# A change to a kernel

A Trainium2 kernel in raw Bass. Each change is traced through the code before it is run; then its result is given, and at the end why.

## The inputs

From the reference program:

~~~python
kernel_name = 'mk_vit_tower_cls_d1_tok_img1024_r4_28602a'
~~~

The reference program's inputs, by name, type and shape:

~~~text
x: float32 [8, 512, 256, 4]
cls_tok: float32 [1, 1, 256]
L0_tok_weight: float32 [256, 4]
L0_tok_weighted_sum: float32 [256, 256]
L0_attn_WQ: float32 [256, 256]
L0_attn_WK: float32 [256, 256]
L0_attn_WV: float32 [256, 256]
L0_attn_WO: float32 [256, 256]
L0_ffn_router_w: float32 [256, 8]
L0_ffn_router_b: float32 [8]
L0_ffn_w1: float32 [8, 256, 64]
L0_ffn_w2: float32 [8, 64, 1024]
L0_ffn_lin2_w: float32 [1024, 256]
L0_ffn_lin2_b: float32 [256]
~~~

## The kernel

This version passes the check below. Parts that the changes do not touch are left out, as marked.

~~~python
from contextlib import ExitStack
import concourse.bass as bass
from concourse import mybir
ALU = mybir.AluOpType
ACT = mybir.ActivationFunctionType
AX_X = mybir.AxisListType.X
F32 = mybir.dt.float32
F32R = mybir.dt.float32r
BF16 = mybir.dt.bfloat16
P = 128
B, S, IN, DD = 8, 512, 256, 4
D, NH, DK = 256, 16, 16
NE, RK, F = 8, 64, 1024
NT = S // P
KX = IN * DD // P
HT = D // P
NC = NE * RK // P
NF = F // P
# ... lines 19 to 34 left out
def tok_uses(t):
    return [("xt", t, 0), ("xt", t, 1), ("tok", t)]
UP_USES = [("zt1", 0), ("zt1", 1), ("qk", 0)]
def tail_uses(new, tiles):
    def filler(*uses):
        return list(uses) if new else []
    out = filler(("qk", 1)) + ([("bt", 3)] if tiles == NT else [])
    out += filler(("qk", 2)) + [("att", 0), ("att", 1)] + filler(("qk", 3))
    out += [("wo", t) for t in range(0, tiles, 2)]
# ... lines 44 to 52 stand in the diff
        elif new:
            out += [("zt1", 0), ("zt1", 1)]
        if q:
            out.append(("bt", q - 1))
        if new and q + 2 < NT:
            out += tok_uses(q + 2)[0:2]
    return out + ([("qk", 0)] if new else [])
W2_USES = [("w2", f) for f in range(NF)]
PRO_ORDER = (
    [("ws", 0), ("ws", 1), ("wt",), ("wrep",)] + [("wtok", k) for k in range(KX)]
    + [("czt", 0), ("czt", 1), ("ck",), ("cv",)]
    + [u for t in range(NT) for u in tok_uses(t)] + UP_USES + tail_uses(True, 1)
# ... lines 65 to 69 left out
OFFSET = {"pro": {u: n for n, u in enumerate(PRO_ORDER)},
          "body": {u: n + len(PRO_ORDER) for n, u in enumerate(BODY_ORDER)},
          "last": {u: n + len(PRO_ORDER) for n, u in enumerate(LAST_ORDER)},
          "end": {u: n + len(PRO_ORDER) + len(LAST_ORDER) - BODY_USES for n, u in enumerate(W2_USES)}}
def wait(eng, sem, value):
    if isinstance(value, int) and value <= 0:
        return
    eng.wait_ge(sem, value)
def first(b):
    return isinstance(b, int) and b == 0
def brought_up(nb):
    return ("pro", 0) if first(nb) else ("body", nb - 1)
def tail_of(b):
    if isinstance(b, int):
        return ("pro", 0) if b == 0 else ("body", b - 1) if b < B else ("last", B - 1)
    return ("body", b - 1)
# ... lines 86 to 88 left out
class Steps:
    def __init__(self, eng, sem):
        self.eng, self.sem, self.base, self.n = eng, sem, 0, 0
    def __call__(self, ins):
        self.n += 1
        ins.then_inc(self.sem, 1)
        self.eng.wait_ge(self.sem, self.base + self.n)
# ... lines 96 to 101 left out
def build(nc, x, cls_tok, weight, wsum, WQ, WK, WV, WO, rw, rb, w1, w2, lw, lb, out):
    ctx = ExitStack()
    with ctx:
        def sb(name, shape, dt=F32):
            return ctx.enter_context(nc.sbuf_tensor(name, shape, dt))
        def sem(name):
            return ctx.enter_context(nc.semaphore(name))
        def overlay(*layouts):
            out = []
            for layout in layouts:
                with ExitStack() as own:
                    keep = ctx if layout is layouts[-1] else own
                    out += [keep.enter_context(nc.sbuf_tensor(name, shape, dt)) for name, shape, dt in layout]
            return out
        bank = [ctx.enter_context(nc.psum_tensor(f"bank{i}", [P, 512], F32)) for i in range(8)]
        scratch = nc.dram_tensor("qk_parts", (3, 4 * P, S), BF16, kind="Internal").ap()
        ident = sb("ident", [P, P])
        identb = sb("identb", [P, P], BF16)
        maskq = sb("maskq", [P, P], BF16)
        maskk = sb("maskk", [P, P], BF16)
        headmask = sb("headmask", [P, HT, NH])
# ... lines 123 to 129 stand in the diff
        rw_sb = sb("rw_sb", [P, HT, NE])
        rb_sb = sb("rb_sb", [P, NE])
        w1_sb = sb("w1_sb", [P, HT, NE * RK])
        w2_hi, w2_lo = sb("w2_hi", [P, NC, F], F32R), sb("w2_lo", [P, NC, F], F32R)
        lw_hi, lw_lo = sb("lw_hi", [P, NF, D], F32R), sb("lw_lo", [P, NF, D], F32R)
        bias = sb("bias", [P, D])
# ... lines 136 to 148 stand in the diff
        mv = sb("mv", [P, 3, NT])
        veps = sb("veps", [P, NT])
        shift = sb("shift", [P, NT])
        rstd = sb("rstd", [P, NT])
        w2_in, lw_in, qs, ks = overlay([("w2_in", [P, NC, F], F32), ("lw_in", [P, NF, D], F32)],
                                       [("qs", [P, NH, S], BF16), ("ks", [P, NH, S], BF16)])
        va = sb("va", [P, NT, NH, 2 * DK])
        cs = sb("cs", [P, NT, NH])
        top = sb("top", [P, NT, NH])
        mhl = sb("mhl", [P, NT, 2 * NH], BF16)
        msum = sb("msum", [P, NT, NH])
# ... lines 160 to 166 stand in the diff
             ("wrep", [P, D], F32),
             ("spread4", [DD, P], F32),
             ("w_sb", [P, HT, DD], F32), ("wT", [DD, D], F32)],
            [("g", [P, 2, S], F32), ("g_hi", [P, 2, S], F32R), ("g_lo", [P, 2, S], F32R)],
            [("ot", [P, 2, S], F32), ("at", [P, NT, D], F32), ("qT", [P, HT, S], F32)])
        num = sb("num", [P, NT, 4, DK + 1])
        rden = sb("rden", [P, NT, 4])
        lgT = sb("lgT", [P, S])
        lg = sb("lg", [P, 2, NT, NE])
        lmax = sb("lmax", [P, NT])
        lsum = sb("lsum", [P, NT])
        cmp1 = sb("cmp1", [P, NT, NE, NE])
# ... lines 179 to 185 stand in the diff
        d_full = [sem(f"d_full{i}") for i in range(SLOTS)]
        d_free = [sem(f"d_free{i}") for i in range(SLOTS)]
        tok_w, attn_w, cls_in, ffn_in, ffn_w, last_bias = (
            sem(n) for n in ("tok_w", "attn_w", "cls_in", "ffn_in", "ffn_w", "last_bias"))
        x_full = [sem(f"x_full{i}") for i in range(2)]
        consts = sem("consts")
        dve_step = sem("dve_step")
        identb_ready, stack_set, va_set = sem("identb_ready"), sem("stack_set"), sem("va_set")
        kblk_ready, vcls_ready = sem("kblk_ready"), sem("vcls_ready")
        hc_ready = sem("hc_ready")
        var_ready, rstd_ready = sem("var_ready"), sem("rstd_ready")
        z_ready = sem("z_ready")
        shift_ready, z_late_ready = sem("shift_ready"), sem("z_late_ready")
        first_ready, second_ready, third_ready = sem("first_ready"), sem("second_ready"), sem("third_ready")
        scr_w, scr_r = sem("scr_w"), sem("scr_r")
        mhl_ready, cs_ready, pcls_ready, ocls_ready = (
            sem(n) for n in ("mhl_ready", "cs_ready", "pcls_ready", "ocls_ready"))
        qs_max = sem("qs_max")
# ... lines 204 to 210 stand in the diff
        lexp = sem("lexp")
        g_used = sem("g_used")
        lin_full, out_ready, out_stored = sem("lin_full"), sem("out_ready"), sem("out_stored")
        def d_at(part, name, b):
            n = OFFSET[part][name]
            i, k = n % SLOTS, n // SLOTS
            return bank[5 + i], d_full[i], d_free[i], k if part == "pro" else b * (BODY_USES // SLOTS) + k
        def s_at(n, b):
# ... lines 219 to 221 left out
            return bank[i], s_full[i], s_free[i], b * (S_USES // SLOTS) + k
        def written(eng, part, name, b):
            ps, full, free, k = d_at(part, name, b)
            eng.wait_ge(full, k + 1)
            return ps, free
        def taken(eng, part, name, b):
            ps, full, free, k = d_at(part, name, b)
            eng.wait_ge(free, k + 1)
# ... lines 230 to 236 left out
        def w1_at(part, t, b):
            if part == "pro" or t == NT - 1:
                return d_at(part, ("w1", t), b)
            return s_at(t, B) if part == "last" else s_at(S_W1 + t, b + 1)
        block = ctx.enter_context(nc.Block())
        @block.sync
        def _(sp):
            def load_x(b, t):
# ... lines 245 to 251 stand in the diff
                for p, ready in enumerate((first_ready, second_ready, third_ready)):
                    sp.wait_ge(ready, 4 * b + 4)
                    sp.dma_start(scratch[p].rearrange("(a r) t -> r a t", r=P), parts[:, p, :, :]).then_inc(scr_w, 16)
                if first(b):
                    sp.wait_ge(ffn_split, 1)
                else:
                    scored(sp, S_USES - 1, b - 1)
                sp.wait_ge(scr_w, 3 * 16 * b + 48)
                for j in range(len(Q_PART)):
                    rows = slice(DK * j, DK * j + DK)
                    q_part = scratch[Q_PART[j]][0:2 * P].rearrange("(h d) t -> d h t", d=DK)
                    k_part = scratch[K_PART[j]][2 * P:4 * P].rearrange("(h d) t -> d h t", d=DK)
                    sp.dma_start(qs[rows, :, :], q_part).then_inc(scr_r, 16)
# ... lines 265 to 271 stand in the diff
            load_x(0, 0)
            load_x(0, 1)
            sp.dma_start(wq[:, :, 0:D], WQ.rearrange("(k p) n -> p k n", p=P)).then_inc(attn_w, 16)
            sp.dma_start(wq[:, :, D:2 * D], WK.rearrange("(k p) n -> p k n", p=P)).then_inc(attn_w, 16)
            sp.dma_start(wv[:, :, :], WV.rearrange("(k p) n -> p k n", p=P)).then_inc(attn_w, 16)
            sp.dma_start(wo[:, :, :], WO.rearrange("(k p) n -> p k n", p=P)).then_inc(attn_w, 16)
            sp.dma_start(rw_sb[:, :, :], rw.rearrange("(k p) n -> p k n", p=P)).then_inc(ffn_in, 16)
            sp.dma_start(rb_sb[:, :], rb.rearrange("(a n) -> a n", a=1).broadcast_to([P, NE])).then_inc(ffn_in, 16)
            for k in range(HT):
                sp.dma_start(w1_sb[:, k, :].rearrange("p (e r) -> p e r", r=RK),
                             w1[:, k * P:(k + 1) * P, :].rearrange("e p r -> p e r")).then_inc(ffn_in, 16)
            sp.dma_start(bias[:, :], lb.rearrange("(a n) -> a n", a=1).broadcast_to([P, D])).then_inc(last_bias, 16)
            load_x(0, 2)
            load_x(0, 3)
            sp.dma_start(w2_in[:, :, :], w2.rearrange("e r f -> (e r) f").rearrange("(c p) f -> p c f", p=P)).then_inc(ffn_w, 16)
            sp.dma_start(lw_in[:, :, :], lw.rearrange("(c p) n -> p c n", p=P)).then_inc(ffn_w, 16)
            stack(0)
            def turn(b, new=True):
                if new:
                    load_x(b + 1, 0)
# ... lines 292 to 298 stand in the diff
                    load_x(b + 1, 2)
                    load_x(b + 1, 3)
                    stack(b + 1)
            turn(0)
            with sp.Fori(1, B - 1) as b:
                turn(b)
            turn(B - 1, False)
            store(B - 1)
            sp.wait_ge(out_stored, 16 * (B + 1))
        @block.gpsimd
        def _(pool):
            G = nc.gpsimd
            step = Steps(pool, consts)
            step(G.memset(ident[:, :], 0.0))
            step(G.affine_select(out=ident[:, :], in_=ident[:, :], compare_op=ALU.not_equal, fill=1.0, base=0,
                            pattern=[[-1, P]], channel_multiplier=1))
            step(G.memset(minus_half[:, :], -0.5))
            step(G.memset(spread[:, :, :], 1.0))
            step(G.memset(spread4[:, :], 0.0))
            step(G.affine_select(out=spread[:, :, :], in_=spread[:, :, :], compare_op=ALU.is_ge, fill=0.0, base=0,
                                 pattern=[[P, 4], [1, P]], channel_multiplier=-4))
            step(G.affine_select(out=spread[:, :, :], in_=spread[:, :, :], compare_op=ALU.is_ge, fill=0.0, base=3,
                            pattern=[[-P, 4], [-1, P]], channel_multiplier=4))
            by_d = spread4[:, :].rearrange("d (i k) -> d i k", k=DD)
            step(G.affine_select(out=by_d, in_=by_d, compare_op=ALU.not_equal, fill=1.0, base=0,
                            pattern=[[0, P // DD], [-1, DD]], channel_multiplier=1))
# ... lines 325 to 335 left out
            step(G.memset(lower[:, :, :], 1.0))
            step(G.affine_select(out=lower[:, :, :], in_=lower[:, :, :], compare_op=ALU.is_gt, fill=0.0, base=0,
                            pattern=[[1, NE], [-1, NE]], channel_multiplier=0))
            sel = select[STACK:P, :]
            step(G.memset(sel, 0.0))
            step(G.affine_select(out=sel, in_=sel, compare_op=ALU.not_equal, fill=-1.0, base=0,
                                 pattern=[[-1, NH]], channel_multiplier=1))
            step(G.affine_select(out=sel, in_=sel, compare_op=ALU.not_equal, fill=-1.0, base=-NH,
                            pattern=[[-1, NH]], channel_multiplier=1))
            assert step.n == CONSTS
            def rsqrt(n, tiles):
                pool.wait_ge(var_ready, n + 1)
                G.tensor_tensor(rstd[:, 0:tiles], veps[:, 0:tiles], minus_half[:, 0:tiles], ALU.pow).then_inc(rstd_ready, 1)
            def third_parts(b, tiles):
                for j in tiles:
                    pool.wait_ge(second_ready, 4 * b + j + 1)
                    if j == 0:
                        wait(pool, scr_w, 48 * b)
                    G.tensor_tensor(parts[:, 2, j, :], rest[:, j % 2, :], parts[:, 1, j, :], ALU.subtract).then_inc(third_ready, 1)
            def cls_values(b):
# ... lines 356 to 358 left out
                wait(pool, num_ready, 4 * b)
                G.tensor_tensor(ocls[:, :, :, :],
                                pcls[:, :, :].rearrange("p t (h a) -> p t h a", a=1).broadcast_to([P, NT, NH, DK + 1]),
# ... lines 362 to 374 stand in the diff
            rsqrt(2, 1)
            third_parts(0, (2, 3))
            add_bias("pro", 0, 0, 1)
# ... lines 378 to 386 left out
            turn("body", 0)
            with pool.Fori(1, B - 1) as b:
                turn("body", b)
            turn("last", B - 1, False)
        @block.scalar
        def _(act):
            A = nc.scalar
            def copy(part, name, b, dst, src):
                ps, free = written(act, part, name, b)
                A.activation(dst, src(ps), ACT.Copy).then_inc(free, 1)
            def first_part(part, b, nb, i):
                if i == 0:
                    wait(act, scr_w, 48 * nb)
                ps, free = written(act, part, ("qk", i), b)
                if i < HT:
                    A.activation(qT[:, i, :], ps[:, :], ACT.Copy)
                A.activation(parts[:, 0, i, :], ps[:, :], ACT.Copy).then_inc(first_ready, 1)
            def second_part(part, b, i):
                taken(act, part, ("qk", i), b)
                A.activation(parts[:, 1, i, :], rest[:, i % 2, :], ACT.Copy).then_inc(second_ready, 1)
            def v_tiles(part, b, t):
                copy(part, ("v", t), b, va[:, t:t + 2, :, 0:DK], lambda ps: ps[:, :].rearrange("p (t h d) -> p t h d", t=2, d=DK))
            def tT_tile(part, b, t):
                ps, free = written(act, part, ("tt", t), b)
                A.activation(tT_hi[:, :, t * P:(t + 1) * P], ps[:, :].rearrange("p (c n) -> p c n", c=NC),
                             ACT.Copy).then_inc(tT_hi_ready, 1)
            def tail(part, b, nb, new, tiles):
# ... lines 414 to 427 left out
                if tiles == NT:
# ... lines 429 to 431 left out
                    ins.then_inc(z_late_ready, 1)
# ... lines 433 to 437 left out
                A.activation(lg[:, 1, 0:tiles, :], lg[:, 1, 0:tiles, :], ACT.Exp).then_inc(lexp, 1)
                for t in range(tiles):
                    tT_tile(part, b, t)
            def gelus(part, b, n):
                for f in range(NF):
                    if f < 2:
                        wait(act, lin_full, b)
                    else:
                        act.wait_ge(g_used, (NF - 1) * b + f - 1)
                    ps, free = written(act, part, ("w2", f), b)
                    A.activation(g[:, f % 2, 0:n], ps[:, 0:n], ACT.Gelu).then_inc(free, 1)
                    taken(act, part, ("w2", f), b)
                    A.activation(g_hi[:, f % 2, 0:n], g[:, f % 2, 0:n], ACT.Copy).then_inc(g_hi_ready, 1)
            def exps(b, c):
                q, kt = (c - 2) // NT, (c - 2) % NT
                if kt == NT - 1:
                    wait(act, pv_full, 4 * b + q + 1)
                else:
                    wait(act, pv_used, (CHUNKS - 4) * b + (NT - 1) * q + kt + 1)
                n = S - P * (c % NT)
                for u, j, w in units_of(c):
                    ps, free = scored(act, u, b)
                    A.activation(pt[:, c % 2, j:j + w, 0:n], ps[:, 0:w * n].rearrange("p (h n) -> p h n", h=w),
                                 ACT.Exp, scale=DK ** -0.5).then_inc(free, 1)
            def copy_h(b):
                part, turn_ = tail_of(b)
                taken(act, part, ("wo", 0 if first(b) else NT - 2), turn_)
                A.activation(hc[:, :, :], hn[:, :, :], ACT.Copy).then_inc(hc_ready, 1)
            def turn(part, b, n, new=True):
# ... lines 467 to 469 left out
                wait(act, ocls_ready, b)
                A.activation(pcls[:, :, :], cs[:, :, :], ACT.Exp, scale=DK ** -0.5).then_inc(pcls_ready, 1)
                for c in range(CHUNKS):
                    exps(b, c)
                tail(part, b, b + 1, new, NT)
            for i in range(HT):
                copy("pro", ("ws", i), 0, wsT[:, i, :], lambda ps: ps[:, 0:D])
            copy("pro", ("wt",), 0, wT[:, :], lambda ps: ps[0:DD, 0:D])
            copy("pro", ("wrep",), 0, wrep[:, :], lambda ps: ps[:, 0:D])
            for ht in range(HT):
# ... lines 480 to 485 stand in the diff
            A.activation(lw_hi[:, :, :], lw_in[:, :, :], ACT.Copy).then_inc(lw_hi_ready, 1)
            tail("pro", 0, 0, True, 1)
            turn("body", 0, P)
            with act.Fori(1, B - 1) as b:
                turn("body", b, S)
            turn("last", B - 1, S, False)
            gelus("end", B, S)
        @block.vector
# ... lines 494 to 500 stand in the diff
                V.tensor_tensor(dif, even[:, :, 1], odd[:, :, 1], ALU.subtract)
                step(V.tensor_tensor(var, even[:, :, 2], odd[:, :, 2], ALU.add))
                V.tensor_scalar(mean, mean, 0.5, None, ALU.mult)
                V.tensor_scalar(var, var, 1.0 / D, EPS, ALU.mult, ALU.add)
                step(V.scalar_tensor_tensor(out=dif, in0=dif, scalar=0.25, in1=dif, op0=ALU.mult, op1=ALU.mult))
                V.tensor_tensor(veps[:, 0:tiles], var, dif, ALU.add).then_inc(var_ready, 1)
                dve.wait_ge(rstd_ready, n + 1)
                if shared:
# ... lines 509 to 521 stand in the diff
                copy(part, ("tok", t), b, hn[:, t, :], lambda ps: ps[:, 0:D])
                taken(dve, part, ("tok", t), b)
                step(V.bn_stats(stats[:, t, :], hn[:, t, :]))
            def split(part, b, nb, j):
                dve.wait_ge(first_ready, 4 * nb + j + 1)
                wait(dve, third_ready, 4 * nb + j - 1)
                ps, free = written(dve, part, ("qk", j), b)
                V.tensor_tensor(rest[:, j % 2, :], ps[:, :], parts[:, 0, j, :], ALU.subtract).then_inc(free, 1)
            def take_z(part, b):
                copy(part, ("zt1", 0), b, zT[:, 0, :], lambda ps: ps[:, :])
                copy(part, ("zt1", 1), b, zT[:, 1, :], lambda ps: ps[:, :])
            def take_group(b, q):
                dve.wait_ge(pv_full, 4 * b + q + 1)
                V.tensor_copy(ot[:, q % 2, :], bank[3 + q % 2][:, :]).then_inc(ot_ready, 1)
            def normalise(part, b, q):
                if q == 0:
                    dve.wait_ge(ocls_ready, b + 1)
                ps, free = written(dve, part, ("bt", q), b)
                group = ps[:, :].rearrange("p (t h d) -> p t h d", t=NT, h=4)
                wait(dve, at_ready, 4 * b + q)
                V.tensor_tensor(num[:, :, :, :], group[:, :, :, 0:DK + 1], ocls[:, :, 4 * q:4 * q + 4, :], ALU.add).then_inc(free, 1)
                taken(dve, part, ("bt", q), b)
# ... lines 544 to 547 left out
                V.tensor_tensor(o, num[:, :, :, 0:DK], r, ALU.mult).then_inc(at_ready, 1)
            def router(part, b, j, tiles):
# ... lines 550 to 559 left out
                V.tensor_tensor(less_max, own_lg, over_experts(lmax), ALU.subtract).then_inc(free, 1)
# ... lines 561 to 576 left out
            def tT_rest(part, b, j, t):
                dve.wait_ge(tT_hi_ready, 1 if part == "pro" else 4 * j - 2 + t)
                ps, free = written(dve, part, ("tt", t), b)
                cols = slice(t * P, (t + 1) * P)
                V.tensor_tensor(tT_lo[:, :, cols], ps[:, :].rearrange("p (c n) -> p c n", c=NC), tT_hi[:, :, cols].bitcast(F32),
                                ALU.subtract).then_inc(free, 1)
            def g_rest(b, f, n):
                dve.wait_ge(g_hi_ready, NF * b + f + 1)
                V.tensor_tensor(g_lo[:, f % 2, 0:n], g[:, f % 2, 0:n], g_hi[:, f % 2, 0:n].bitcast(F32), ALU.subtract).then_inc(g_lo_ready, 1)
            def take_cls(nb):
                wait(dve, pcls_ready, nb)
                ps, free = scored(dve, S_CLS, nb)
                V.tensor_copy(cs[:, :, :], ps[:, 0:NT * NH].rearrange("p (t h) -> p t h", h=NH)).then_inc(free, 1)
            def tail(part, b, j, new, tiles):
# ... lines 591 to 599 left out
                copy(part, ("att", 1), b, aT[:, 1, 0:tiles * P], lambda ps: ps[:, 0:tiles * P])
                if new:
                    split(part, b, j, 3)
                for t in range(0, tiles, 2):
# ... lines 604 to 610 stand in the diff
                    taken(dve, part, ("wo", t), b)
                    for i in range(t, t + w):
                        ins = V.bn_stats(stats[:, i, :], x1[:, i, :])
                    step(ins)
                n = {"pro": 2, "last": 2 * B + 1}[part] if part != "body" else 2 * b + 4
                layer_norm(n, x1, tiles, tiles == NT)
                copy(part, ("zt2", 1), b, aT[:, 1, 0:tiles * P], lambda ps: ps[:, 0:tiles * P])
# ... lines 618 to 621 left out
                for t in range(tiles):
                    if t >= 2:
                        written(dve, part, ("tt", t - 2), b)
                    ps, full, free, k = w1_at(part, t, b)
                    dve.wait_ge(full, k + 1)
                    V.tensor_tensor(tm[:, t % 2, :].rearrange("p (e r) -> p e r", r=RK), ps[:, :].rearrange("p (e r) -> p e r", r=RK),
                                    mw[:, t, :].rearrange("p (e a) -> p e a", a=1).broadcast_to([P, NE, RK]), ALU.mult).then_inc(free, 1)
                    if t >= 2:
                        tT_rest(part, b, j, t - 2)
                for t in range(max(tiles - 2, 0), tiles):
# ... lines 632 to 640 stand in the diff
                        g_rest(b, i // 8, tiles * P)
                    n = P * (qt + 1)
                    ps, free = scored(dve, S_MAX + i, b)
                    V.tensor_reduce(top[:, qt, h:h + w], ps[:, 0:w * n].rearrange("p (h n) -> p h n", h=w), AX_X, ALU.max).then_inc(free, 1)
# ... lines 645 to 649 left out
                V.tensor_tensor(lo, top[:, :, :], hi, ALU.subtract).then_inc(mhl_ready, 1)
                dve.wait_ge(mhl_ready, b + 1)
                step(V.tensor_tensor(msum[:, :, :], hi, lo, ALU.add))
                V.tensor_tensor(cs[:, :, :], cs[:, :, :], msum[:, :, :], ALU.subtract).then_inc(cs_ready, 1)
                g_rest(b, NF - 2, tiles * P)
# ... lines 655 to 657 left out
                score_taken(dve, S_MT, b)
            def spread_rows(q):
                V.tensor_copy(qs[STACK:P, 4 * q:4 * q + 4, :],
# ... lines 661 to 680 stand in the diff
                    if new and q + 1 < NT:
                        take_h(part, b, q + 1)
                    if new and q + 2 == NT:
                        layer_norm(2 * b + 3, hn, NT)
# ... lines 685 to 688 left out
                    if new and q + 2 < NT:
                        take_x(part, b, q + 2, 0)
                        take_x(part, b, q + 2, 1)
                tail(part, b, b + 1, new, NT)
            dve.wait_ge(consts, CONSTS)
# ... lines 694 to 700 stand in the diff
            V.memset(vcls[:, :, DK:DK + 1], 1.0).then_inc(vcls_ready, 1)
            taken(dve, "pro", ("wrep",), 0)
            def w2_rest(c):
                dve.wait_ge(w2_hi_ready, c + 1)
# ... lines 705 to 711 stand in the diff
            ins.then_inc(kblk_ready, 1)
            taken(dve, "pro", ("cv",), 0)
            V.tensor_copy(at[:, 0, :].rearrange("p (h d) -> p h d", d=DK), vcls[:, :, 0:DK]).then_inc(vcls_ready, 1)
            for t in range(NT):
                take_x("pro", 0, t, 0)
                take_x("pro", 0, t, 1)
# ... lines 718 to 721 left out
            layer_norm(1, hn, NT)
# ... lines 723 to 726 left out
            V.tensor_tensor(lw_lo[:, :, :], lw_in[:, :, :], lw_hi[:, :, :].bitcast(F32), ALU.subtract).then_inc(ffn_split, 1)
            dve.wait_ge(ffn_split, 1)
            V.tensor_copy(ks[STACK:P, :, :], select[STACK:P, :].rearrange("p (h a) -> p h a", a=1).broadcast_to([P - STACK, NH, S])).then_inc(stack_set, 1)
            tail("pro", 0, 0, True, 1)
            before = step.n
            turn("body", 0, 1)
            per = step.n - before
            with dve.Fori(1, B - 1) as b:
                step.loop(b - 1, per)
                turn("body", b, NT)
# ... lines 737 to 742 left out
        def _(pe):
            T = nc.tensor
            def d_bank(part, name, b):
                ps, full, free, k = d_at(part, name, b)
                wait(pe, free, k)
                return ps, full
            def s_bank(n, b):
                ps, full, free, k = s_at(n, b)
                wait(pe, free, k)
                return ps, full
            def transpose_tiles(part, name, b, src, tiles):
                for ht in range(HT):
                    ps, full = d_bank(part, (name, ht), b)
                    for t in range(tiles):
                        ins = T.transpose(ps[:, t * P:(t + 1) * P], src[:, t, ht * P:(ht + 1) * P], ident[:, :])
                    ins.then_inc(full, 1)
            def xt(part, b, t, half):
                nb = 0 if part == "pro" else b + 1
                if half == 0:
                    pe.wait_ge(x_full[t % 2], 32 * nb + 16 * (t // 2) + 16)
                ps, full = d_bank(part, ("xt", t, half), b)
                for k in range(4):
                    ins = T.transpose(ps[:, k * P:(k + 1) * P], xin[:, t % 2, (4 * half + k) * P:(4 * half + k + 1) * P], ident[:, :])
                ins.then_inc(full, 1)
            def tok(part, b, t, quarter):
                if quarter % 2 == 0:
                    taken(pe, part, ("xt", t, quarter // 2), b)
                if quarter == 0:
                    ps, full = d_bank(part, ("tok", t), b)
# ... lines 772 to 779 stand in the diff
                ps, full = d_bank(part, name, b)
                for k in range(HT):
                    ins = T.matmul(ps[:, 0:width], lhs(k), rhs(k), start=(k == 0), stop=(k == HT - 1))
                ins.then_inc(full, 1)
            def bring_up(part, b):
                def zt1(ht):
                    ps, full = d_bank(part, ("zt1", ht), b)
                    for t in range(NT):
                        ins = T.transpose(ps[:, t * P:(t + 1) * P], z[:, t, ht * P:(ht + 1) * P], ident[:, :])
# ... lines 789 to 792 left out
                def after_norm():
                    pe.wait_ge(z_ready, 2 if part == "pro" else 2 * b + 4)
# ... lines 795 to 798 left out
            def qk_tile(part, b, j):
                project(part, ("qk", j), b, lambda k: wq[:, k, j * P:(j + 1) * P], lambda k: zT[:, k, :], S)
# ... lines 801 to 819 left out
            def w1_tile(part, b, t):
                ps, full, free, used = w1_at(part, t, b)
                wait(pe, free, used)
                for k in range(HT):
                    ins = T.matmul(ps[:, :], aT[:, k, t * P:(t + 1) * P], w1_sb[:, k, :], start=(k == 0), stop=(k == HT - 1))
                ins.then_inc(full, 1)
            def weighted(part, b, t):
                _, _, weighted_tile, k = w1_at(part, t, b)
                pe.wait_ge(weighted_tile, k + 1)
                ps, full = d_bank(part, ("tt", t), b)
                for c in range(NC):
                    ins = T.transpose(ps[:, c * P:(c + 1) * P], tm[:, t % 2, c * P:(c + 1) * P], ident[:, :])
                ins.then_inc(full, 1)
            def tail(part, b, new, tiles):
# ... lines 834 to 852 left out
                for t in range(0, tiles, 2):
                    pair(part, "wo", b, t, tiles, aT, wo, one_score)
# ... lines 855 to 859 left out
                pe.wait_ge(z_ready, 2 * b + 5 if part == "body" else {"pro": 3, "last": 2 * B + 2}[part])
                if tiles == NT:
                    pe.wait_ge(z_late_ready, b + 1)
# ... lines 863 to 867 left out
                for k in range(HT):
                    ins = T.matmul(ps[0:NE, 0:tiles * P], rw_sb[:, k, :], aT[:, k, 0:tiles * P], start=(k == 0), stop=(k == HT - 1))
                ins.then_inc(full, 1)
                w1_tile(part, b, 0)
                taken(pe, part, ("lt",), b)
                ps, full = d_bank(part, ("rt",), b)
# ... lines 874 to 882 stand in the diff
                    pe.wait_ge(ffn_split, 1)
                ps, full = d_bank(part, ("w2", f), b)
                width = n // 2 if f == 0 and n == S else n
                for t0 in range(0, n, width):
                    if f == 0:
                        for t in range(t0 // P, (t0 + width) // P):
                            taken(pe, tail_of(b)[0], ("tt", t), tail_of(b)[1])
                    for c in range(NC):
                        for p, (w, act) in enumerate(((w2_hi, tT_hi), (w2_hi, tT_lo), (w2_lo, tT_hi))):
                            ins = T.matmul(ps[:, t0:t0 + width], w[:, c, f * P:(f + 1) * P], act[:, c, t0:t0 + width],
                                           start=(c == 0 and p == 0), stop=(c == NC - 1 and p == 2), skip_group_check=True)
                        if c < NC - 1:
# ... lines 895 to 897 left out
            def ffn_out(part, b, f, n, between=lambda: None):
                pe.wait_ge(g_lo_ready, NF * b + f + 1)
                if f == 0:
                    wait(pe, ot_ready, 4 * b)
                for t in range(n // P):
                    for p, (act, w) in enumerate(((g_hi, lw_hi), (g_hi, lw_lo), (g_lo, lw_hi))):
                        ins = T.matmul(bank[3 + t // 2][:, D * (t % 2):D * (t % 2 + 1)], act[:, f % 2, t * P:(t + 1) * P], w[:, f, :],
                                       start=(f == 0 and t % 2 == 0 and p == 0), stop=(f == NF - 1 and p == 2), skip_group_check=True)
                    if t < n // P - 1:
                        between()
                ins.then_inc(g_used if f < NF - 1 else lin_full, 1)
# ... lines 909 to 949 left out
            def values(b, c):
# ... lines 951 to 954 left out
                if kt == 0:
                    if q < 2:
                        pe.wait_ge(out_ready, 4 * b + 1)
# ... lines 958 to 978 left out
            def turn(part, b, n, new=True):
# ... lines 980 to 984 left out
                for f in range(NF - 1):
# ... lines 986 to 991 left out
                ffn_mid(part, b, NF - 1, n)
                if new:
                    xt(part, b, 0, 0)
                    xt(part, b, 0, 1)
                turn_maxima(b)
# ... lines 997 to 1006 stand in the diff
            pe.wait_ge(consts, CONSTS)
            pe.wait_ge(identb_ready, 1)
            pe.wait_ge(tok_w, 32)
            for i in range(HT):
                ps, full = d_bank("pro", ("ws", i), 0)
                for a in range(HT):
                    ins = T.transpose(ps[:, a * P:(a + 1) * P], ws_sb[:, a, i * P:(i + 1) * P], ident[:, :])
                ins.then_inc(full, 1)
            ps, full = d_bank("pro", ("wt",), 0)
            for a in range(HT):
                ins = T.transpose(ps[0:DD, a * P:(a + 1) * P], w_sb[:, a, :], ident[:, :])
            ins.then_inc(full, 1)
            taken(pe, "pro", ("wt",), 0)
            ps, full = d_bank("pro", ("wrep",), 0)
            T.matmul(ps[:, 0:D], spread4[:, :], wT[:, :], start=True, stop=True).then_inc(full, 1)
            both("pro", "ws", 0)
            for k in range(KX):
# ... lines 1024 to 1030 stand in the diff
            for ht in range(HT):
                for k in range(HT):
                    ins = T.matmul(ps[:, ht * P:(ht + 1) * P], wq[:, k, D + ht * P:D + (ht + 1) * P], zT[:, k, 0:P],
                                   start=(k == 0), stop=(k == HT - 1))
            ins.then_inc(full, 1)
            project("pro", ("cv",), 0, lambda k: zT[:, k, 0:P], lambda k: wv[:, k, :], D)
            for i in range(KX):
                taken(pe, "pro", ("wtok", i), 0)
            for t in range(NT):
                for half in range(2):
                    xt("pro", 0, t, half)
                for i in range(4):
                    tok("pro", 0, t, i)
# ... lines 1044 to 1047 left out
            turn("body", 0, P)
            with pe.Fori(1, B - 1) as b:
                turn("body", b, S)
            turn("last", B - 1, S, False)
            for f in range(NF):
                ffn_mid("end", B, f, S)
                if f:
                    ffn_out("end", B, f - 1, S)
# ... lines 1056 to 1074 left out
~~~

## The check

Each version is built for the chip and then run in the instruction-level simulator with its race detector on. The run must end, and the outputs must be finite and agree with the reference within bounds. A version can fail by a data race, a semaphore race, a deadlock, NaN or inf, wrong values, a read of memory that it has not written, or a refusal by the build. The simulator fills memory that was never written with NaN and refuses most reads of bytes that still belong to an earlier tile.

## Change 1, to the kernel above

~~~diff
--- before.py
+++ after.py
@@ -44,9 +44,9 @@
     out += filler(("v", 0), ("v", 2)) + [("zt2", 0), ("zt2", 1), ("lt",)]
     if tiles < NT:
         return out + [("w1", 0), ("rt",), ("tt", 0)]
-    return out + [("rt",), ("w1", 3)] + [("tt", t) for t in range(tiles)]
+    return out + [("rt",), ("tt", 0), ("w1", 3)] + [("tt", t) for t in range(1, tiles)]
 def attention_uses(new):
-    out = tok_uses(0) + tok_uses(1)[0:2] if new else []
+    out = tok_uses(0)[0:2] + tok_uses(1)[0:2] + [("tok", 0)] if new else []
     for q in range(4):
         if new and q + 1 < NT:
             out.append(("tok", q + 1))
@@ -123,7 +123,7 @@
         lower = sb("lower", [P, NE, NE])
         minus_half = sb("minus_half", [P, NT])
         select = sb("select", [P, NH], BF16)
-        wtok = sb("wtok", [P, KX, D])
+        wtok_hi, wtok_lo = sb("wtok_hi", [P, KX, D], F32R), sb("wtok_lo", [P, KX, D], F32R)
         wq = sb("wq", [P, HT, 2 * D])
         wv = sb("wv", [P, HT, D])
         wo = sb("wo", [P, HT, D])
@@ -136,13 +136,12 @@
         vcls = sb("vcls", [P, NH, DK + 1])
         kc = sb("kc", [P, HT])
         kblk = sb("kblk", [P, HT, NH])
-        xin = sb("xin", [P, 2, IN * DD])
-        xT, parts = overlay([("xT", [P, 4, 4 * P], F32)], [("parts", [P, 3, 4, S], BF16)])
+        z, tm, xin = overlay([("z", [P, NT, D], F32), ("tm", [P, 2, NE * RK], F32)], [("xin", [P, 2, IN * DD], F32)])
+        parts, xT_hi, xT_lo = overlay([("parts", [P, 3, 4, S], BF16)],
+                                      [("xT_hi", [P, 4, 4 * P], F32R), ("xT_lo", [P, 4, 4 * P], F32R)])
         hn = sb("hn", [P, NT, D])
         hc = sb("hc", [P, NT, D])
         x1 = sb("x1", [P, NT, D])
-        x1b = sb("x1b", [P, NT, D])
-        z = sb("z", [P, NT, D])
         zT = sb("zT", [P, HT, S])
         aT = sb("aT", [P, HT, S])
         stats = sb("stats", [P, NT, 6])
@@ -160,7 +159,7 @@
         mT = sb("mT", [P, S], BF16)
         pcls = sb("pcls", [P, NT, NH])
         ocls = sb("ocls", [P, NT, NH, DK + 1])
-        tT_hi, tT_lo, pt = overlay([("tT_hi", [P, NC, S], F32R), ("tT_lo", [P, NC, S], F32R)], [("pt", [P, 2, 4, S], F32)])
+        wtok, tT_hi, tT_lo, pt = overlay([("wtok", [P, KX, D], F32)], [("tT_hi", [P, NC, S], F32R), ("tT_lo", [P, NC, S], F32R)], [("pt", [P, 2, 4, S], F32)])
         wsT, ws_sb, spread, wrep, spread4, w_sb, wT, g, g_hi, g_lo, ot, at, qT = overlay(
             [("wsT", [P, IN // P, D], F32), ("ws_sb", [P, HT, IN], F32),
              ("spread", [P, 4, P], F32),
@@ -179,7 +178,6 @@
         cmp2 = sb("cmp2", [P, NT, NE, NE])
         rank = sb("rank", [P, NT, NE])
         mw = sb("mw", [P, NT, NE])
-        tm = sb("tm", [P, 2, NE * RK])
         rest = tm
         s_full = [sem(f"s_full{i}") for i in range(SLOTS)]
         s_free = [sem(f"s_free{i}") for i in range(SLOTS)]
@@ -204,7 +202,8 @@
         pv_used = sem("pv_used")
         pv_full, ot_ready = sem("pv_full"), sem("ot_ready")
         num_ready, at_ready = sem("num_ready"), sem("at_ready")
-        x1b_ready = sem("x1b_ready")
+        bias_added = sem("bias_added")
+        wtok_ready, wtok_hi_ready = sem("wtok_ready"), sem("wtok_hi_ready")
         w2_hi_ready, lw_hi_ready, ffn_split = sem("w2_hi_ready"), sem("lw_hi_ready"), sem("ffn_split")
         tT_hi_ready = sem("tT_hi_ready")
         g_hi_ready, g_lo_ready = sem("g_hi_ready"), sem("g_lo_ready")
@@ -245,7 +244,8 @@
                 if t >= 2:
                     written(sp, brought_up(b)[0], ("xt", t - 2, 1), brought_up(b)[1])
                 elif not first(b):
-                    written(sp, brought_up(b - 1)[0], ("xt", t + 2, 1), brought_up(b - 1)[1])
+                    part, turn_ = tail_of(b - 1)
+                    written(sp, part, ("tt", 0 if part == "pro" else NT - 1), turn_)
                 sp.dma_start(xin[:, t % 2, :], x[b, t * P:(t + 1) * P, :]).then_inc(x_full[t % 2], 16)
             def stack(b):
                 wait(sp, scr_r, 2 * len(Q_PART) * 16 * b)
@@ -265,7 +265,7 @@
                     sp.dma_start(ks[rows, :, :], k_part).then_inc(scr_r, 16)
             def store(b):
                 sp.wait_ge(out_ready, 4 * b + 5)
-                sp.dma_start(out[b, 1:, :].rearrange("(t p) d -> p t d", p=P), x1b[:, :, :]).then_inc(out_stored, 16)
+                sp.dma_start(out[b, 1:, :].rearrange("(t p) d -> p t d", p=P), x1[:, :, :]).then_inc(out_stored, 16)
             sp.dma_start(ws_sb[:, :, :], wsum.rearrange("(a p) i -> p a i", p=P)).then_inc(tok_w, 16)
             sp.dma_start(w_sb[:, :, :], weight.rearrange("(a p) d -> p a d", p=P)).then_inc(tok_w, 16)
             sp.dma_start(hc[:, 0, :], cls_tok[0].broadcast_to([P, D])).then_inc(cls_in, 16)
@@ -292,7 +292,7 @@
                     load_x(b + 1, 1)
                 if first(b):
                     sp.wait_ge(out_ready, 1)
-                    sp.dma_start(out[:, 0, :], x1b[0:B, 0, :]).then_inc(out_stored, 16)
+                    sp.dma_start(out[:, 0, :], x1[0:B, 0, :]).then_inc(out_stored, 16)
                 else:
                     store(b - 1)
                 if new:
@@ -362,13 +362,14 @@
                                 vcls[:, :, :].rearrange("p (a h) d -> p a h d", a=1).broadcast_to([P, NT, NH, DK + 1]),
                                 ALU.mult).then_inc(ocls_ready, 1)
             def add_bias(part, b, j, tiles):
-                taken(pool, part, ("wo", 2 * ((tiles - 1) // 2)), b)
-                wait(pool, out_stored, 16 * j)
+                pool.wait_ge(z_ready, 2 * b + 5 if part == "body" else {"pro": 3, "last": 2 * B + 2}[part])
+                if tiles == NT:
+                    pool.wait_ge(z_late_ready, b + 1)
                 if first(j):
                     pool.wait_ge(last_bias, 16)
-                G.tensor_tensor(x1b[:, 0:tiles, :], x1[:, 0:tiles, :],
+                G.tensor_tensor(x1[:, 0:tiles, :], x1[:, 0:tiles, :],
                                 bias[:, :].rearrange("p (a d) -> p a d", a=1).broadcast_to([P, tiles, D]),
-                                ALU.add).then_inc(x1b_ready, 1)
+                                ALU.add).then_inc(bias_added, 1)
             rsqrt(0, 1)
             rsqrt(1, NT)
             third_parts(0, (0, 1))
@@ -480,6 +481,9 @@
                 copy("pro", ("czt", ht), 0, zT[:, ht, 0:P], lambda ps: ps[:, 0:P])
             copy("pro", ("ck",), 0, kc[:, :], lambda ps: ps[:, 0:HT * P].rearrange("p (a n) -> p a n", n=P)[:, :, 0])
             copy("pro", ("cv",), 0, vcls[:, :, 0:DK], lambda ps: ps[:, 0:D].rearrange("p (h d) -> p h d", d=DK))
+            for k in range(KX):
+                act.wait_ge(wtok_ready, k + 1)
+                A.activation(wtok_hi[:, k, :], wtok[:, k, :], ACT.Copy).then_inc(wtok_hi_ready, 1)
             act.wait_ge(ffn_w, 32)
             for c in range(NC):
                 A.activation(w2_hi[:, c, :], w2_in[:, c, :], ACT.Copy).then_inc(w2_hi_ready, 1)
@@ -494,7 +498,7 @@
         def _(dve):
             V = nc.vector
             step = Steps(dve, dve_step)
-            def layer_norm(n, src, tiles, shared=False):
+            def layer_norm(n, src, tiles, shared=False, dst=z):
                 even, odd = stats[:, 0:tiles, 0:3], stats[:, 0:tiles, 3:6]
                 mean, dif, var = mv[:, 0, 0:tiles], mv[:, 1, 0:tiles], mv[:, 2, 0:tiles]
                 V.tensor_tensor(mean, even[:, :, 1], odd[:, :, 1], ALU.add)
@@ -509,13 +513,18 @@
                     V.scalar_tensor_tensor(out=shift[:, :], in0=mean, scalar=-1.0, in1=rstd[:, :], op0=ALU.mult,
                                            op1=ALU.mult).then_inc(shift_ready, 1)
                 for t in range(2 if shared else tiles):
-                    ins = V.tensor_scalar(z[:, t, :], src[:, t, :], mv[:, 0, t:t + 1], rstd[:, t:t + 1], ALU.subtract, ALU.mult)
+                    ins = V.tensor_scalar(dst[:, t, :], src[:, t, :], mv[:, 0, t:t + 1], rstd[:, t:t + 1], ALU.subtract, ALU.mult)
                 ins.then_inc(z_ready, 1)
             def copy(part, name, b, dst, src):
                 ps, free = written(dve, part, name, b)
                 V.tensor_copy(dst, src(ps)).then_inc(free, 1)
             def take_x(part, b, t, half):
-                copy(part, ("xt", t, half), b, xT[:, 2 * (t % 2) + half, :], lambda ps: ps[:, :])
+                if part != "pro" and (t, half) == (0, 0):
+                    dve.wait_ge(scr_w, 48 * b + 48)
+                ps, free = written(dve, part, ("xt", t, half), b)
+                i = 2 * (t % 2) + half
+                step(V.tensor_copy(xT_hi[:, i, :], ps[:, :]))
+                V.tensor_tensor(xT_lo[:, i, :], ps[:, :], xT_hi[:, i, :].bitcast(F32), ALU.subtract).then_inc(free, 1)
             def take_h(part, b, t):
                 if part != "pro" and t == 0:
                     dve.wait_ge(hc_ready, b + 1)
@@ -604,7 +613,7 @@
                     w = min(2, tiles)
                     if part != "pro" and t == 0:
                         dve.wait_ge(hc_ready, b + 1)
-                        dve.wait_ge(x1b_ready, b + 1)
+                        dve.wait_ge(out_stored, 16 * j)
                     ps, free = written(dve, part, ("wo", t), b)
                     V.tensor_tensor(x1[:, t:t + w, :], ps[:, 0:w * D].rearrange("p (t d) -> p t d", t=w), hc[:, t:t + w, :],
                                     ALU.add).then_inc(free, 1)
@@ -632,9 +641,9 @@
                     tT_rest(part, b, j, t)
             def finish(b, tiles):
                 dve.wait_ge(lin_full, b + 1)
-                dve.wait_ge(x1b_ready, b + 1)
+                dve.wait_ge(bias_added, b + 1)
                 for t in range(tiles):
-                    V.tensor_tensor(x1b[:, t, :], bank[3 + t // 2][:, D * (t % 2):D * (t % 2 + 1)], x1b[:, t, :], ALU.add).then_inc(out_ready, 1)
+                    V.tensor_tensor(x1[:, t, :], bank[3 + t // 2][:, D * (t % 2):D * (t % 2 + 1)], x1[:, t, :], ALU.add).then_inc(out_ready, 1)
             def maxima(b, tiles):
                 for i, (qt, h, w) in enumerate(MAX_UNITS):
                     if i % 8 == 0:
@@ -661,20 +670,20 @@
                               mT[STACK:P, :].rearrange("p (a t) -> p a t", a=1).broadcast_to([P - STACK, 4, S])).then_inc(qs_max, 1)
             def turn(part, b, tiles, new=True):
                 maxima(b, tiles)
+                g_rest(b, NF - 1, tiles * P)
                 max_rows(b)
                 spread_rows(0)
-                g_rest(b, NF - 1, tiles * P)
                 if new:
                     take_x(part, b, 0, 0)
                     take_x(part, b, 0, 1)
+                    take_x(part, b, 1, 0)
+                    take_x(part, b, 1, 1)
                 spread_rows(1)
                 finish(b, tiles)
                 spread_rows(2)
                 spread_rows(3)
                 if new:
                     take_h(part, b, 0)
-                    take_x(part, b, 1, 0)
-                    take_x(part, b, 1, 1)
                 for q in range(4):
                     if q:
                         take_group(b, q - 1)
@@ -694,7 +703,7 @@
             V.tensor_copy(identb[:, :], ident[:, :]).then_inc(identb_ready, 1)
             dve.wait_ge(cls_in, 16)
             step(V.bn_stats(stats[:, 0, :], hc[:, 0, :]))
-            layer_norm(0, hc, 1)
+            layer_norm(0, hc, 1, dst=x1)
             V.memset(lgT[:, :], 0.0)
             V.memset(va[:, :, :, DK:DK + 1], 1.0)
             V.memset(va[:, :, :, DK + 1:2 * DK], 0.0).then_inc(va_set, 1)
@@ -705,7 +714,9 @@
                 V.tensor_tensor(w2_lo[:, c, :], w2_in[:, c, :], w2_hi[:, c, :].bitcast(F32), ALU.subtract)
             for k in range(KX):
                 ps, free = written(dve, "pro", ("wtok", k), 0)
-                V.tensor_tensor(wtok[:, k, :], ps[:, 0:D], wrep[:, :], ALU.mult).then_inc(free, 1)
+                V.tensor_tensor(wtok[:, k, :], ps[:, 0:D], wrep[:, :], ALU.mult).then_inc(wtok_ready, 1)
+                dve.wait_ge(wtok_hi_ready, k + 1)
+                V.tensor_tensor(wtok_lo[:, k, :], wtok[:, k, :], wtok_hi[:, k, :].bitcast(F32), ALU.subtract).then_inc(free, 1)
             taken(dve, "pro", ("ck",), 0)
             for ht in range(HT):
                 ins = V.tensor_scalar(kblk[:, ht, :], headmask[:, ht, :], kc[:, ht:ht + 1], None, ALU.mult)
@@ -772,8 +783,9 @@
                 else:
                     ps, full, _, _ = d_at(part, ("tok", t), b)
                 for k in (2 * quarter, 2 * quarter + 1):
-                    ins = T.matmul(ps[:, 0:D], xT[:, 2 * (t % 2) + k // 4, (k % 4) * P:(k % 4 + 1) * P], wtok[:, k, :],
-                                   start=(k == 0), stop=(k == KX - 1), skip_group_check=True)
+                    for p, (xs, w) in enumerate(((xT_hi, wtok_hi), (xT_hi, wtok_lo), (xT_lo, wtok_hi))):
+                        ins = T.matmul(ps[:, 0:D], xs[:, 2 * (t % 2) + k // 4, (k % 4) * P:(k % 4 + 1) * P], w[:, k, :],
+                                       start=(k == 0 and p == 0), stop=(k == KX - 1 and p == 2), skip_group_check=True)
                 if quarter == 3:
                     ins.then_inc(full, 1)
             def project(part, name, b, lhs, rhs, width):
@@ -874,9 +886,12 @@
                 for t in range(tiles):
                     ins = T.transpose(ps[:, t * P:(t + 1) * P], lgT[:, t * P:(t + 1) * P], ident[:, :])
                 ins.then_inc(full, 1)
+                for t in range(1, tiles - 1):
+                    w1_tile(part, b, t)
+                weighted(part, b, 0)
+                if tiles == NT:
+                    w1_tile(part, b, NT - 1)
                 for t in range(1, tiles):
-                    w1_tile(part, b, t)
-                for t in range(tiles):
                     weighted(part, b, t)
             def ffn_mid(part, b, f, n, between=lambda: None):
                 if f == 0 and first(b):
@@ -997,10 +1012,10 @@
                 ffn_out(part, b, NF - 2, n)
                 ffn_out(part, b, NF - 1, n)
                 if new:
+                    xt(part, b, 1, 0)
+                    xt(part, b, 1, 1)
                     for i in range(4):
                         tok(part, b, 0, i)
-                    xt(part, b, 1, 0)
-                    xt(part, b, 1, 1)
                 for q in range(4):
                     attend_group(part, b, q, new)
                 tail(part, b, new, NT)
@@ -1024,7 +1039,7 @@
                 ps, full = d_bank("pro", ("wtok", k), 0)
                 T.matmul(ps[:, 0:D], spread[:, k % 4, :], wsT[:, k // 4, :], start=True, stop=True).then_inc(full, 1)
             pe.wait_ge(z_ready, 1)
-            transpose_tiles("pro", "czt", 0, z, 1)
+            transpose_tiles("pro", "czt", 0, x1, 1)
             both("pro", "czt", 0)
             pe.wait_ge(attn_w, 64)
             ps, full = d_bank("pro", ("ck",), 0)
~~~

### Trace

1. The hunks in order.
- Use lists: `("tt", 0)` now precedes `("w1", 3)`, and `("tok", 0)` follows the four `xt` uses of tiles 0 and 1.
- `wtok` becomes `wtok_hi`/`wtok_lo` in F32R.
- `z`+`tm` share bytes with `xin`. `parts` shares bytes with `xT_hi`+`xT_lo`. `x1b` is gone.
- Plain `wtok` joins the `tT_hi`/`pt` overlay, and `tm` is declared earlier.
- Semaphores `bias_added`, `wtok_ready` and `wtok_hi_ready` replace `x1b_ready`.
- `load_x` waits on a `tt` use. Both stores read `x1`.
- `add_bias` works in place on `x1`, after `z_ready` and `z_late_ready`.
- ACT gains eight `wtok_hi` copies, placed after the `cv` copy.
- DVE: `layer_norm` gets `dst`, `take_x` splits into hi and lo, `wo` waits on `out_stored`, and `finish` works on `x1`. `g_rest(NF-1)` and `take_x(1)` move earlier. The first norm writes `x1`. The `wtok` loop waits on ACT.
- PE: `tok` issues three products, the `w1`/`weighted` order changes, `xt(1)` goes before `tok(0)`, and `czt` reads `x1`.

2. Overlay sizes. `overlay` keeps only its last layout, so that one must be the largest. `z` is 4*256*4 = 4096 bytes and `tm` is 2*512*4 = 4096 bytes, against 8192 for `xin`. `parts` is 3*4*512*2 = 12288 bytes, against 16384 for the two `xT` tensors. `wtok` is 8192 bytes, inside the 16384 of `pt`. None spills past the kept layout.

3. May `xin` for the next image overwrite live `z` or `tm`? `load_x(1, 0)` waits for `("tt", 0)` of "pro". PE has by then transposed `z` for `zt2` and read `tm[:, 0]`, and matmuls complete in program order. The `rest` readers are ACT and Pool; `stack(0)` comes earlier on SP and waits `sp.wait_ge(ready, 4 * b + 4)` for all three parts. For a body turn `tail_of(b)` gives `("body", b-1)` and `("tt", 3)`, the last reader of `tm`. The waits cover it.

4. `parts` against `xT`. In turn b, `dve.wait_ge(scr_w, 48 * b + 48)` waits for the three 16-count DMAs of each image 0..b, so `parts` has been read out. The next write of `parts` follows the `qk` matmul, which PE issues after every `tok`. Ordered both ways.

5. `x1` in place. `z_ready` ordinals: norm n raises it to n+1, so 3 for "pro", 2b+5 for a body turn and 2B+2 at the end, all as printed. `z_late_ready` b+1 covers ACT's reads. `bias_added` reaches b+1 before `finish(b)`. SP stores once per turn, so after turn b `out_stored` is 16(b+1), which equals the `16 * j` in the tail with j = b+1. Turn 0 gives 16 and the last gives 16B. The counts agree.

6. The rotation in the tail. Slots in order: `zt2_0`, `zt2_1`, `lt`, `rt`, `tt0`, `w1_3`, `tt1`, `tt2`, `tt3`. PE issues `rt`, `w1` 1 and 2 (on s banks), `weighted(0)`, `w1` 3, `weighted(1)`. DVE at t=2 needs `tt0`, which is issued before anything that waits on t=2. `tt2` needs `tT_rest(0)`, which DVE runs after its t=2 product. No cycle.

7. `g_rest(NF-1)` before `max_rows`. It needs gelu 7, which needs `g_used` at 7b+6, and that comes from `ffn_out` of f=0..5. The printed calls after `turn_maxima` are only f=6 and f=7. Line 654's `g_rest(b, NF - 2, tiles * P)` uses `tiles`, which belongs to `maxima`, so 6 still precedes 7. The loop lines 986 to 991 are left out, so the placement of f=0..5 is not fully visible.

8. Does the new handshake in the prologue close? DVE, per k:
`V.tensor_tensor(wtok[:, k, :], ps[:, 0:D], wrep[:, :], ALU.mult).then_inc(wtok_ready, 1)`, then `dve.wait_ge(wtok_hi_ready, k + 1)`, and only the `wtok_lo` subtraction does `.then_inc(free, 1)`.
So a `wtok` bank is now freed only after ACT has produced `wtok_hi[k]`.

9. Where is ACT then? Its stream is `ws`, `wt`, `wrep`, `copy("pro", ("czt", ht), ...)` twice, `ck`, `cv`, and only then `act.wait_ge(wtok_ready, k + 1)` with the copy. `copy` begins with `written`, which waits for the full count of that use.

10. PE's stream is `ws`, `wt`, `wrep`, then `for k in range(KX): ps, full = d_bank("pro", ("wtok", k), 0)` with its matmul, then `pe.wait_ge(z_ready, 1)` and `transpose_tiles("pro", "czt", 0, x1, 1)`. So `czt` comes behind all eight `wtok` matmuls.

11. Running the slots. `bank[5 + i]` with eight banks allows at most SLOTS = 3. `PRO_ORDER` numbers are ws 0 and 1, wt 2, wrep 3, wtok0 4, wtok1 5, wtok2 6, wtok3 7.
- wtok0 is slot 1, k=1, and needs ws1 freed: ACT does it.
- wtok1 is slot 2, k=1, and needs wt freed: done.
- wtok2 is slot 0, k=2, and needs wrep freed: done.
- wtok3 is slot 1, k=2, and needs `d_free[1]` at 2. Increments are ws1 (1) and wtok0 (2).

The wtok0 increment is DVE's `wtok_lo[0]`, which waits for `wtok_hi_ready` at 1. ACT gives that only after the `czt`, `ck` and `cv` copies. ACT's `czt` copy waits for a transpose that PE issues after wtok3. PE waits for DVE, DVE for ACT, ACT for PE.

12. Could something break the circle? Engines take their streams in order, and the only run-ahead the Trainium skill's TensorE page grants is LDWEIGHTS pulled ahead, never a transpose past a blocked matmul. `wtok_hi_ready` has one printed incrementer, the ACT loop. `czt` (n=12) shares slot 0 with wtok2 and wtok5, so no early fill of its count helps: its full count is 5, and PE has raised `d_full[0]` only for ws0, wrep and wtok2, which is 3. With fewer slots the stall comes sooner. The circle stands.

13. Weighing. The overlays, the in-place `x1` and the reordered rotation hold as far as printed. The `wtok` split puts ACT's conversion behind copies whose producer sits behind the banks that this conversion must release. The stall is met in the prologue on every schedule, before any output is written. Forecast: the run stops with PE, DVE and ACT waiting on each other.

Verdict before the run: it deadlocks (chance of passing: 3 in 100).

### Result

The version deadlocked.

~~~text
DeadlockException: Deadlock detected!
simulate(): machine quiescent with 55 timeline(s) still parked — deadlock:
  core 0 I-1165: parked on SemWait { wait: SyncWait { sync_type: semaphore, id: 150, ant_name: Some("wtok_hi_ready"), wait_mode: sem_ge_imm, wait_value: Some(1), wait_reg: None }, receive_overhead_ns: 7 }
  core 0 I-2490: parked on SemWait { wait: SyncWait { sync_type: semaphore, id: 110, ant_name: Some("d_free1"), wait_mode: sem_ge_imm, wait_value: Some(2), wait_reg: None }, receive_overhead_ns: 29 }
[cut]
~~~

## Trying a fix

Steps 8 to 12 found this circle. Of the two uncut parks, `wtok_hi_ready` at 1 is DVE's and `d_free1` at 2 is PE's for wtok3. ACT must convert before its `czt` copies, the only printed order that frees the banks first.

~~~diff
--- before.py
+++ after.py
@@ -478,11 +478,11 @@
             copy("pro", ("wt",), 0, wT[:, :], lambda ps: ps[0:DD, 0:D])
             copy("pro", ("wrep",), 0, wrep[:, :], lambda ps: ps[:, 0:D])
+            for k in range(KX):
+                act.wait_ge(wtok_ready, k + 1)
+                A.activation(wtok_hi[:, k, :], wtok[:, k, :], ACT.Copy).then_inc(wtok_hi_ready, 1)
             for ht in range(HT):
                 copy("pro", ("czt", ht), 0, zT[:, ht, 0:P], lambda ps: ps[:, 0:P])
             copy("pro", ("ck",), 0, kc[:, :], lambda ps: ps[:, 0:HT * P].rearrange("p (a n) -> p a n", n=P)[:, :, 0])
             copy("pro", ("cv",), 0, vcls[:, :, 0:DK], lambda ps: ps[:, 0:D].rearrange("p (h d) -> p h d", d=DK))
-            for k in range(KX):
-                act.wait_ge(wtok_ready, k + 1)
-                A.activation(wtok_hi[:, k, :], wtok[:, k, :], ACT.Copy).then_inc(wtok_hi_ready, 1)
             act.wait_ge(ffn_w, 32)
             for c in range(NC):
~~~

ACT now meets the `wtok` uses in the order in which PE fills their banks: `wrep`, then the eight conversions, then `czt`, `ck` and `cv`. Each conversion needs only DVE's product, so `d_free1` can reach 2 and PE can pass to `czt`. No count or space total changes. The remaining risk is a second fault behind the stall, in the shared bytes, in-place `x1` or the left-out lines; the printed waits appear to cover these. Chance of passing: 85 in 100.

The patched version passed the check.

The run confirms that the stall is gone and that no second fault stood behind it in the simulator; the patched version was not run on a chip. The patch cures the fault and gives up no part of the change; `czt`, `ck` and `cv` now follow the conversions. That ACT "must convert before its `czt` copies" is too strong: a separate DVE loop of multiplies ahead of all waits on `wtok_hi_ready`, each with `.then_inc(free, 1)`, would free the banks too.

## Why change 1 failed

The rule comes from the code: each engine's stream runs in order, so a bank comes back only if nothing ahead of its release, on any engine in the chain, needs work that the bank's producer issues only after it takes the bank again. In the passing kernel DVE's multiply raised `free` itself, with no ACT step between.

A chip would hang too (not run): the Trainium skill's page on debugging hangs lists unsatisfiable waits as a usual cause.

The trace in hindsight. The forecast before change 1 was right. Steps 8 to 11 decided it, and step 12 closed the ways out; these hold against the message and the recount.

Step 7 left the place of `ffn_out` for f=0..5 open because lines are omitted; the patched version passes with that order unchanged, which settles that doubt for the simulator. Steps 3 to 6 rested partly on omitted lines in the tails, and the same pass supports them.

To carry over. When a bank's release is moved behind another engine's new step, place that step in the engine's stream and check that nothing ahead of it needs work which the bank's producer issues only after reusing the bank.
